# A change to a kernel

A Trainium2 kernel in raw Bass. Each change is traced through the code before it is run; then its result is given, and at the end why.

## The inputs

From the reference program:

~~~python
kernel_name = 'mk_prb_d1_jaxref_r8_79b53e'
~~~

The reference program's inputs, by name, type and shape:

~~~text
L0_attn_x: float32 [8, 256, 128]
L0_attn_norm_g: float32 [128]
L0_attn_norm_b: float32 [128]
L0_attn_Wq: float32 [128, 1024]
L0_attn_Wkv: float32 [128, 2048]
L0_attn_q_scale: float32 [64]
L0_attn_k_scale: float32 [64]
L0_attn_null_kv: float32 [16, 4, 64]
L0_attn_Wout: float32 [1024, 128]
L0_ffn_sg_w: float32 [256, 128]
L0_ffn_su_w: float32 [256, 128]
L0_ffn_sd_w: float32 [128, 256]
L0_ffn_router_w: float32 [8, 128]
L0_ffn_routing_bias: float32 [8]
L0_ffn_wg: float32 [8, 256, 128]
L0_ffn_wu: float32 [8, 256, 128]
L0_ffn_wd: float32 [8, 128, 256]
~~~

## The kernel

This version passes the check below. Parts that the changes do not touch are left out, as marked.

~~~python
from contextlib import ExitStack
import concourse.bass as bass
from concourse import mybir
F32 = mybir.dt.float32
F32R = mybir.dt.float32r
BF16 = mybir.dt.bfloat16
I32 = mybir.dt.int32
U32 = mybir.dt.uint32
ALU = mybir.AluOpType
ACT = mybir.ActivationFunctionType
AX = mybir.AxisListType
P = 128
BATCH, SEQ, DIM = 8, 256, 128
HEADS, DH, NNULL = 16, 64, 2
INNER = HEADS * DH
E, I, TOPK = 8, 256, 2
NT = BATCH * SEQ // P
TB = SEQ // P
PAIRS = HEADS // 2
K0 = NNULL + P
K1 = NNULL + SEQ
KS = K0 + K1
SIM_SCALE = 8.0
LN_EPS = 1e-5
L2_EPS2 = 1e-24
MASKED = -1e30
SLOPES = [2.0 ** (-0.5 * (h + 1)) for h in range(HEADS)]
SLOT_TILES = NT * TOPK + E - 1
SLOTS = SLOT_TILES * P
AHEAD = 5
DRAIN = 9
RX, RY, RH = 8, 4, 4
RP = 6
def build(nc, a, out):
    with ExitStack() as ctx:
        def sb(name, shape, dt=F32):
            return ctx.enter_context(nc.sbuf_tensor(name, shape, dt))
        def sem(name):
            return ctx.enter_context(nc.semaphore(name))
        bank = [ctx.enter_context(nc.psum_tensor(f"bank{i}", [P, 512], F32)) for i in range(8)]
        xg_dram = nc.dram_tensor("slot_x", [SLOTS, DIM], F32).ap()
        yg_dram = nc.dram_tensor("slot_y", [SLOTS, DIM], F32).ap()
# ... lines 43 to 56 left out
        unull = sb("unull", [96, DIM], F32R)
        wts = sb("wts", [P, NT, TOPK])
        slot = sb("slot", [P, NT, TOPK], I32)
        tile_expert = sb("tile_expert", [P, SLOT_TILES], I32)
        mhalf = sb("mhalf", [P, 64])
        rslope = sb("rslope", [P, HEADS])
        g_col, b_col = sb("g_col", [P, 1]), sb("b_col", [P, 1])
        arena_a = sb("arena_a", [P, HEADS * K1 + TB * INNER + PAIRS * SEQ])
        free_at = [0, NT * P, HEADS * K1, HEADS * K1 + NT * P]
        x_all, xc, sq0, xn1 = (arena_a[:, i:i + NT * P].rearrange("p (t d) -> p t d", d=DIM) for i in free_at)
        kT = arena_a[:, 0:PAIRS * K1].rearrange("p (c k) -> p c k", k=K1)
        qT = arena_a[:, HEADS * K1:HEADS * K1 + PAIRS * SEQ].rearrange("p (c q) -> p c q", q=SEQ)
        v = arena_a[:, HEADS * K1 + PAIRS * SEQ:HEADS * K1 + PAIRS * SEQ + TB * INNER].rearrange("p (t d) -> p t d", d=INNER)
        arena_b = sb("arena_b", [P, 11008])
        at = [0]
        def carve(n):
            at[0] += n
            return arena_b[:, at[0] - n:at[0]]
        raw_gu = carve(4 * E * P).rearrange("p (w g d) -> p w g d", w=2, d=DIM)
        raw_d = carve(E * I).rearrange("p (e i) -> p e i", i=I)
        raw_sgu = carve(4 * P).rearrange("p (w c d) -> p w c d", w=2, d=DIM)
        raw_sd = carve(I)
        raw_w = carve(3 * INNER)
        assert at[0] <= 11008
        at[0] = 0
        ktok = [carve(INNER) for _ in range(2)]
        qtok = [carve(INNER) for _ in range(2)]
        sqb = [carve(512) for _ in range(2)]
        loop_from = at[0]
        mth, mga = ([carve(I) for _ in range(2)] for _ in range(2))
        mh = [carve(I) for _ in range(RH)]
        mx_in = [carve(DIM) for _ in range(RX)]
        my = [carve(DIM) for _ in range(RY)]
        at[0] = loop_from
        sim = [carve(KS) for _ in range(2)]
        prob = carve(RP * KS).rearrange("p (h k) -> p h k", k=KS)
        th = carve(I)
        hs = carve(2 * I).rearrange("p (c q) -> p c q", q=SEQ)
        yT = carve(SEQ)
        xres = carve(TB * DIM).rearrange("p (t d) -> p t d", d=DIM)
        yg = carve(TB * TOPK * DIM).rearrange("p (t c d) -> p t c d", c=TOPK, d=DIM)
        z0, z1, z2 = (carve(TB * DIM).rearrange("p (t d) -> p t d", d=DIM) for _ in range(3))
        assert at[0] <= 11008
        probT = [sb(f"probT{i}", [P, 3 * P]) for i in range(2)]
        arena_r = sb("arena_r", [P, 2048], F32R)
        rt = [0]
        def carve_r(n):
            rt[0] += n
            return arena_r[:, rt[0] - n:rt[0]]
        xs1, xs2 = ([[carve_r(SEQ), carve_r(SEQ)]] for _ in range(2))
        mxT = [[carve_r(P), carve_r(P)] for _ in range(RH)]
        mhT = [sb(f"mhT{i}", [P, I]) for i in range(2)]
        rt[0] = 4 * SEQ
        for ring in (xs1, xs2):
            ring.append([carve_r(SEQ), carve_r(SEQ)])
        oT = [sb(f"oT{i}", [P, SEQ]) for i in range(2)]
        opair = bank[4][:, 0:SEQ]
        pnT = sb("pnT", [96, SEQ], F32R)
        pnull = sb("pnull", [P, TB, HEADS * NNULL])
        nmx = sb("nmx", [P, HEADS, TB])
        den = sb("den", [P, HEADS, TB])
        rden = sb("rden", [P, HEADS, TB])
        ssq = [sb(f"ssq{i}", [P, HEADS // 2]) for i in range(2)]
        ssm, rpow, rnorm = (sb(n, [P, 8, HEADS // 2]) for n in ("ssm", "rpow", "rnorm"))
        slot_now = sb("slot_now", [P, TB, TOPK], I32)
        w_now = sb("w_now", [P, TB, TOPK])
        rw_raw, rwT = sb("rw_raw", [E, DIM]), sb("rwT", [P, E + 1])
        rbias = sb("rbias", [P, E])
        scratch = sq0.rearrange("p t d -> p (t d)")
        at[0] = 0
        def three_d(n, m):
            at[0] += n * m
            return scratch[:, at[0] - n * m:at[0]].rearrange("p (n m) -> p n m", m=m)
        lg, lth, pr, top, place = (three_d(NT, E) for _ in range(5))
        oh, pick = ([three_d(NT, E) for _ in range(TOPK)] for _ in range(2))
        tot, incl, excl, off = (three_d(E, NT) for _ in range(4))
        cmp = three_d(SLOT_TILES, E)
        topi = sb("topi", [P, NT, 8], U32)
        topf = sb("topf", [P, NT, TOPK])
        lgs = sb("lgs", [P, NT, E])
        psum2, prec = sb("psum2", [P, NT]), sb("prec", [P, NT])
        iota_e, iota_s = sb("iota_e", [P, E]), sb("iota_s", [P, SLOT_TILES])
        ohs = sb("ohs", [P, NT, E], BF16)
        seg = sb("seg", [P, E, NT])
        ntile_i = sb("ntile_i", [P, E], I32)
        ntf, ntile, tend, tstart, base = (sb(n, [P, E]) for n in ("ntf", "ntile", "tend", "tstart", "base"))
        one8 = sb("one8", [P, E])
        slotf = sb("slotf", [P, NT, TOPK])
        tef, tef2 = sb("tef", [P, SLOT_TILES]), sb("tef2", [P, SLOT_TILES])
        xsum = [sb(f"xsum{i}", [P, NT]) for i in range(2)]
        nmean = [sb(f"nmean{i}", [P, NT]) for i in range(2)]
        vsum = [sb(f"vsum{i}", [P, NT]) for i in range(2)]
        var = [sb(f"var{i}", [P, NT]) for i in range(2)]
        rstd = [sb(f"rstd{i}", [P, NT]) for i in range(2)]
        qsc, ksc = sb("qsc", [P, 1]), sb("ksc", [P, 1])
        nraw = sb("nraw", [32, 2, DH])
        nsq, nss, nsm, nr = sb("nsq", [32, DH]), sb("nss", [32, 1]), sb("nsm", [32, 1]), sb("nr", [32, 1])
        nkT = sb("nkT", [P, HEADS * NNULL])
        nk2, nv2 = sb("nk2", [32, 2, DH]), sb("nv2", [32, 2, DH])
        nvT = probT[1][:, 0:PAIRS * 36]
        zeros = probT[0][:, 0:DIM]
        S = {n: sem(n) for n in [
            "x_in0", "x_in1", "rw_in", "small_in", "gu_in", "d_in", "w_in", "o_in", "zero_in",
            "consts", "poolc", "xc1_ready", "sq_ready", "var_ready", "rstd_ready", "xn1a_ready", "xn1b_ready", "xn2_ready",
            "nm2_ready", "pchain",
            "t_ps", "t_ev", "rw_ps", "rw_ev", "lg_ps", "lg_ready", "lth_ready", "ohs_ready", "rank_ps",
            "chain", "slots_ready", "scattered", "w_ps", "w_hi", "w_lo", "wraw_hi", "wraw_lo",
            "n_sm", "n_r", "n2_ready", "n_ps", "nvT_ready", "u_ps", "un_hi", "un_ready", "kdim_ready", "kt_null",
            "nvz",
            "m_xps", "m_xhi", "m_xlo", "m_gups", "m_th", "m_ga", "m_h", "m_hps", "m_hT", "m_yps", "m_yev",
            "xhi", "xlo", "ksq", "red", "ssm_ready", "pw", "r_ready", "kqn",
            "sh_th", "sh_a", "sh_h",
            "sps", "ttr", "exp", "rd", "pn", "ptps", "ptev_a", "ptev_d", "pvd", "oev", "oread",
            "pnc", "pn_hi", "pn_lo", "yev", "zc", "fin", "stored", "res_in", "gath", "passed", "now",
        ]}
        g = type("Sems", (), S)
        block = ctx.enter_context(nc.Block())
        m_in = [sem(f"m_in{r}") for r in range(RX)]
        filled = [sem(f"side{i}_filled") for i in range(2)]
        left = [sem(f"side{i}_left") for i in range(2)]
        m_out = [sem(f"m_out{r}") for r in range(RY)]
        def bc(ap, n):
            return ap.unsqueeze(2).to_broadcast([ap.shape[0], ap.shape[1], n])
        def front(ap, n):
            return ap.unsqueeze(1).to_broadcast([ap.shape[0], n, ap.shape[1]])
        def staged(st, lag):
            return st - lag if 0 <= st - lag < SLOT_TILES else None
        def uses(r, ring):
            return len(range(r, SLOT_TILES, ring))
        side = [bank[5], bank[7]]
        JOBS = [[(1, "next", "kq", 0, 1, 0), (2, "prev", "pn", 0, 0, 0), (4, "next", "kq", 0, 1, 1), (5, "next", "kq", 0, 0, 0),
                 (6, "next", "kq", 0, 0, 1), (7, "prev", "yt", 0, 0, 0), (8, "own", "v", 1, 0, 1), (11, "next", "kq", 1, 1, 1),
                 (12, "next", "kq", 1, 0, 0), (13, "next", "kq", 1, 0, 1), (14, "next", "v", 0, 0, 0), (15, "next", "v", 0, 0, 1)],
                [(0, "own", "tr", 1, 1, 0), (1, "own", "tr", 1, 1, 1), (2, "own", "tr", 1, 0, 0), (3, "own", "tr", 1, 0, 1),
                 (4, "own", "v", 1, 0, 0), (5, "own", "sh", 0, 0, 0), (7, "next", "kq", 1, 1, 0), (8, "own", "sh", 1, 0, 0),
                 (10, "next", "tr", 0, 1, 0), (11, "next", "tr", 0, 1, 1), (12, "next", "tr", 0, 0, 0), (13, "next", "tr", 0, 0, 1)]]
        FIRST_KQ = [[(0, "next", "kq", 0, 1, t), (1, "next", "kq", 0, 0, t), (2, "next", "kq", 1, 1, t), (3, "next", "kq", 1, 0, t)]
                    for t in range(TB)]
        READY = [[(0, "next", "tr", 0, 1, 0), (1, "next", "tr", 0, 0, 0), (2, "next", "v", 0, 0, 0)],
                 [(0, "next", "tr", 0, 1, 1), (1, "next", "tr", 0, 0, 1), (2, "next", "v", 0, 0, 1)]]
        PARTS = {"ahead": ("next",), "ready": ("next",), "first": ("next", "own"), "mid": ("next", "own", "prev"),
                 "last": ("own", "prev"), "drain": ("prev",)}
        def part_jobs(part, i):
            if part in ("ahead", "ready"):
                return (FIRST_KQ if part == "ahead" else READY)[i]
            return [job for job in JOBS[i] if job[1] in PARTS[part]]
        def count(part, i, until=HEADS):
            return sum(1 for job in part_jobs(part, i) if job[0] < until)
        def behind(part, b, s, lag):
            if s < lag:
                part, b, s = {"mid": "mid", "last": "mid", "drain": "last"}.get(part), b - 1, s + HEADS
            return [(part, b, job) for job in jobs(part, b, s - lag)] if part else []
# ... lines 209 to 226 left out
        def nth(c, w, t):
            return 4 * c + 2 * (1 - w) + t
        def head_at(part, s, lag):
            h = s - lag
            return h if (("own" if h >= 0 else "prev") in PARTS[part]) else None
        groups = [([raw_gu[:, w, 2 * e + c, :] for w in range(2) for c in range(2)],
                   [t[:, e, :] for t in egu], "gu") for e in range(E)]
# ... lines 234 to 238 left out
        EARLY = 4
        def splits(n):
            return sum(1 for _, dst, _ in groups[:n] if len(dst) == 2)
        def settled(eng):
            eng.sem_inc(g.passed, 1)
        @block.sync
        def _(sync):
# ... lines 246 to 260 left out
            sync.dma_start(wo[:], a["L0_attn_Wout"].rearrange("(c p) d -> p c d", p=P)).then_inc(g.o_in, 16)
            sync.wait_ge(g.scattered, 16 * NT * TOPK)
            sync.wait_ge(g.wraw_lo, 2)
            def experts():
                for st in range(SLOT_TILES + 7):
                    n = staged(st, 0)
                    if n is not None:
                        if n >= RX:
                            sync.wait_ge(g.m_xps, n - RX + 1)
                        sync.dma_start(mx_in[n % RX][:], xg_dram[n * P:(n + 1) * P, :]).then_inc(m_in[n % RX], 16)
                    n = staged(st, 7)
                    if n is not None:
                        sync.wait_ge(g.m_yev, n + 1)
                        sync.dma_start(yg_dram[n * P:(n + 1) * P, :], my[n % RY][:]).then_inc(m_out[n % RY], 16)
            experts()
            ov = out.rearrange("b (t p) d -> b p t d", p=P)
            xb = a["L0_attn_x"].rearrange("b (t p) d -> b p t d", p=P)
            for b in range(BATCH):
                sync.wait_ge(g.fin, b + 1)
                sync.dma_start(xres, xb[bass.ds(b, 1)].rearrange("a p t d -> p (a t) d")).then_inc(g.res_in, 16)
                sync.wait_ge(g.fin, b + 2)
                sync.dma_start(ov[bass.ds(b, 1)].rearrange("a p t d -> p (a t) d"), z2).then_inc(g.stored, 16)
            sync.wait_ge(g.stored, 16 * (BATCH + 1))
        @block.gpsimd
        def _(pool):
# ... lines 286 to 311 left out
            for half in range(2):
                tt = slice(half * NT // 2, (half + 1) * NT // 2)
                pool.wait_ge(g.var_ready, half + 1)
                gp.tensor_tensor(rstd[0][:, tt], var[0][:, tt], mhalf[:, tt], ALU.pow).then_inc(g.rstd_ready, 1)
            tt = slice(NT // 2, NT)
            pool.wait_ge(g.xc1_ready, 2)
            pool.wait_ge(g.rstd_ready, 2)
            gp.tensor_tensor(xn1[:, tt, :], xc[:, tt, :], bc(rstd[0][:, tt], DIM), ALU.mult).then_inc(g.xn1b_ready, 1)
            pool.wait_ge(g.nm2_ready, 1)
            gp.tensor_tensor(vsum[1][:], nmean[1][:], nmean[1][:], ALU.mult).then_inc(g.pchain, 1)
# ... lines 322 to 332 left out
            def scatter(n):
                pool.indirect_dma_start(xg_dram, bass.IndirectOffsetOnAxis(ap=slot[:, n // TOPK, n % TOPK:n % TOPK + 1], axis=0),
                                        xn1[:, n // TOPK, :], None).then_inc(g.scattered, 16)
            def norms(b, job):
                kind, c, w, t, i, n = job
# ... lines 338 to 350 left out
            def scale_by_norm(b, job):
                kind, c, w, t, i, n = job
                if kind == "kq":
                    j = nth(c, w, t)
                    pool.wait_ge(g.r_ready, 8 * (b + 1) + j + 1)
                    pool.wait_ge(left[i], n + 1)
                    rows = (qtok if w else ktok)[t][:, c * 512:(c + 1) * 512].rearrange("p (h d) -> p h d", d=DH)
                    gp.tensor_tensor(rows, rows, bc(rnorm[:, j, :], DH), ALU.mult).then_inc(g.kqn, 1)
            def split_for_queries(n):
                xs, cols = xs2[n % 2], bass.ds(n * SEQ, SEQ)
                gp.tensor_copy(xs[0], xn2T[:, cols]).then_inc(g.xhi, 1)
                pool.wait_ge(g.xhi, 2 * n + 1)
                gp.tensor_tensor(xs[1], xn2T[:, cols], xs[0].bitcast(F32), ALU.subtract).then_inc(g.xlo, 1)
            def entry(part, b, steps=range(HEADS)):
                whose = PARTS[part]
                nb = b + 1
                for s in steps:
                    if s == 0 and part == "first":
                        split_for_queries(1)
                    if s == 1 and "next" in whose and part != "ready":
                        for _, _, (kind, c, w, t, i, n) in (x for lag in range(1, HEADS) for x in behind(part, b, s, lag)):
                            if (kind, c) == ("sh", 1):
                                pool.wait_ge(filled[i], n + 1)
                        xs, cols = xs1[nb % 2], bass.ds(nb * SEQ, SEQ)
                        gp.tensor_copy(xs[0], xn1T[:, cols]).then_inc(g.xhi, 1)
                        pool.wait_ge(g.xhi, 2 * nb + 2)
                        gp.tensor_tensor(xs[1], xn1T[:, cols], xs[0].bitcast(F32), ALU.subtract).then_inc(g.xlo, 1)
                    h = head_at(part, s, 2)
                    for _, job_b, job in (behind(part, b, s, 1) if part != "ahead" else []):
                        norms(job_b, job)
                        scale_by_norm(job_b, job)
                    if h is not None and h % 2:
                        p = h // 2
                        pool.wait_ge(g.pn, TB * (HEADS * b + h + 1))
                        if p == 0 and part != "first":
                            pool.wait_ge(g.pn_hi, 2 * b)
                        settled(pool)
                        q = p % PAIRS
                        two = prob[:, (HEADS * b + h) % RP - 1:(HEADS * b + h) % RP + 1, :]
                        for t, c0 in ((0, 0), (1, K0)):
                            gp.tensor_copy(pnull[:, t, 4 * q:4 * q + 4].rearrange("p (h n) -> p h n", n=2),
                                           two[:, :, c0:c0 + NNULL]).then_inc(g.pnc, 1)
                    if s == 3 and "next" in whose and nb + 1 < BATCH:
                        for _, _, (kind, c, w, t, i, n) in (x for lag in range(1, HEADS) for x in behind(part, b, s, lag)):
                            if (kind, c, w, t) == ("kq", 1, 1, 1) and part != "first":
                                pool.wait_ge(filled[i], n + 1)
                        split_for_queries(nb + 1)
                    if s == 10 and "own" in whose:
                        pool.wait_ge(g.fin, b + 1)
                        settled(pool)
                        gp.tensor_copy(slot_now[:], slot[:, bass.ds(b * TB, TB), :]).then_inc(g.now, 1)
                        gp.tensor_copy(w_now[:], wts[:, bass.ds(b * TB, TB), :]).then_inc(g.now, 1)
                        pool.wait_ge(g.now, 2 * b + 2)
                        settled(pool)
                        for t in range(TB):
                            for c in range(TOPK):
                                pool.indirect_dma_start(yg[:, t, c, :], None, yg_dram,
                                                        bass.IndirectOffsetOnAxis(ap=slot_now[:, t, c:c + 1], axis=0)
                                                        ).then_inc(g.gath, 16)
            for n in range(NT * TOPK):
                if n == 8:
                    pool.wait_ge(g.n_sm, 1)
                    gp.tensor_tensor(nr[:], nsm[:], mhalf[0:32, 0:1], ALU.pow).then_inc(g.n_r, 1)
                scatter(n)
            for s in range(AHEAD):
                for _, job_b, job in behind("ahead", -1, s, 1):
                    norms(job_b, job)
                    scale_by_norm(job_b, job)
            for r in range(RY):
                pool.wait_ge(m_out[r], 16 * uses(r, RY))
            entry("first", 0)
            for b in range(1, BATCH - 1):
                entry("mid", b)
            entry("last", BATCH - 1)
            entry("drain", BATCH, range(DRAIN))
        @block.scalar
        def _(act):
            sc = nc.scalar
            act.dma_start(rw_raw[:], a["L0_ffn_router_w"]).then_inc(g.rw_in, 16)
            col = [("L0_attn_norm_g", g_col[:]), ("L0_attn_norm_b", b_col[:])]
            col += [(f"L0_attn_{w}_scale", t[r:r + DH, :]) for w, t in (("q", qsc), ("k", ksc)) for r in (0, DH)]
            act.dma_start(rbias[:], a["L0_ffn_routing_bias"].rearrange("(o e) -> o e", o=1).to_broadcast([P, E])).then_inc(g.small_in, 16)
            for n, t in col:
                act.dma_start(t, a[n].rearrange("(p o) -> p o", o=1)).then_inc(g.small_in, 16)
            act.dma_start(nraw[:], a["L0_attn_null_kv"].rearrange("h (n w) d -> (h n) w d", w=2)).then_inc(g.small_in, 16)
            def split_group(n):
                srcs, dst, _ = groups[n]
                if len(dst) == 1:
                    return
                w = len(srcs) * P
                act.wait_ge(g.w_ps, n + 1)
                sc.activation(dst[0], bank[n % EARLY][:, 0:w], ACT.Copy).then_inc(g.w_hi, 1)
            def squares(half):
                tt = slice(half * NT // 2, (half + 1) * NT // 2)
                act.wait_ge(g.xc1_ready, half + 1)
                sc.activation(sq0[:, tt, :], xc[:, tt, :], ACT.Square).then_inc(g.sq_ready, 1)
            def turned_out(i):
                act.wait_ge(g.t_ps, i + 1)
                cols = slice(i % 4 * 512, (i % 4 + 1) * 512)
                ps = bank[4 + i % 2][:]
                if i < 8:
                    sc.activation((xn2T if i < 4 else xn1T)[:, cols], ps, ACT.Copy).then_inc(g.t_ev, 1)
                else:
                    sc.activation(xn2T[:, cols], ps, ACT.Identity, scale=g_col[:, 0:1], bias=b_col[:, 0:1]).then_inc(g.t_ev, 1)
# ... lines 455 to 486 left out
            def nulls():
                act.wait_ge(g.u_ps, 1)
                for r in (0, 32):
                    sc.activation(unull[r:r + 32, :], bank[6][0:32, 320:320 + DIM], ACT.Copy).then_inc(g.un_hi, 1)
                for half in range(2):
                    r = slice(half * DH, half * DH + DH)
                    sc.activation(kT[r, :, 0:NNULL],
                                  nkT[r, :].rearrange("p (q c) -> p q c", c=4)[:, :, 2 * half:2 * half + 2],
                                  ACT.Copy).then_inc(g.kt_null, 1)
            def side_out(part, b, job):
# ... lines 497 to 506 left out
                if kind == "tr":
                    if c == 0 and part != "ready":
                        act.wait_ge(g.sps, HEADS * b + HEADS // 2)
                    if c == 1 and part != "first":
                        act.wait_ge(g.sps, HEADS * b)
                    tt = slice(t * P, (t + 1) * P)
                    if w == 0:
                        ins = sc.activation(kT[:, 4 * c:4 * c + 4, NNULL + t * P:NNULL + (t + 1) * P],
                                            side[i][:].rearrange("p (q k) -> p q k", k=P), ACT.Copy,
                                            scale=kdim[:, 0:1])
                    else:
                        ins = sc.activation(qT[:, 4 * c:4 * c + 4, tt],
                                            side[i][:].rearrange("p (q k) -> p q k", k=P), ACT.Copy)
                    ins.then_inc(left[i], 1)
                if kind == "v":
                    if part == "ready":
                        act.wait_ge(g.scattered, 16 * NT * TOPK)
                    if c == 0 and part != "ready":
                        act.wait_ge(g.pvd, PAIRS * b + PAIRS // 2)
                    if c == 1 and part != "first":
                        act.wait_ge(g.pvd, PAIRS * b)
                    sc.activation(v[:, t, c * 512:(c + 1) * 512], side[i][:], ACT.Copy).then_inc(left[i], 1)
# ... lines 529 to 532 left out
                if kind == "pn":
                    for r in (0, 64):
                        sc.activation(pnT[r:r + 32, :], side[i][0:32, 0:SEQ], ACT.Copy).then_inc(g.pn_hi, 1)
            def entry(part, b, steps=range(HEADS)):
                whose = PARTS[part]
                nb = b + 1
                for s in steps:
                    h = head_at(part, s, 5)
                    if h is not None and h % 2:
                        p = h // 2
                        act.wait_ge(g.pvd, PAIRS * b + p + 1)
# ... lines 544 to 548 left out
                    h = head_at(part, s, 3)
                    if h is not None and h % 2 == 1:
                        act.wait_ge(g.ptps, HEADS * b + h + 1)
                        if part != "first" or h >= 2:
                            act.wait_ge(g.pvd, PAIRS * b + h // 2)
                        sc.activation(probT[1][:], bank[3][:, 0:3 * P], ACT.Copy).then_inc(g.ptev_a, 1)
                    if s == 6 and "prev" in whose:
                        act.wait_ge(g.oread, PAIRS * b)
                        act.wait_ge(g.fin, b)
                        sc.activation(yT, bank[6][:, 0:SEQ], ACT.Copy).then_inc(g.yev, 1)
                    h = head_at(part, s, 1)
                    if h is not None:
                        if part != "first" or h >= RP:
                            act.wait_ge(g.ptps, HEADS * b + h - RP + 1)
                            act.wait_ge(g.pnc, 2 * (PAIRS * b + (h - RP) // 2 + 1))
                        act.wait_ge(g.ttr, TB * (HEADS * b + h + 1))
                        for t, c in ((0, slice(0, K0)), (1, slice(K0, KS))):
                            sc.activation(prob[:, (HEADS * b + h) % RP, c], sim[h % 2][:, c], ACT.Exp, scale=-1.0,
# ... lines 567 to 606 left out
        def _(dve):
            ve = nc.vector
            chain = [0]
            def link(ins):
                chain[0] += 1
                ins.then_inc(g.chain, 1)
                dve.wait_ge(g.chain, chain[0])
            def split_group(n):
                srcs, dst, _ = groups[n]
                w = len(srcs) * P
                if len(dst) == 1:
                    dve.wait_ge(g.w_ps, n + 1)
                    ve.tensor_copy(dst[0], bank[n % EARLY][:, 0:w]).then_inc(g.w_lo, 1)
                    return
                dve.wait_ge(g.w_hi, splits(n + 1))
                ve.tensor_tensor(dst[1], bank[n % EARLY][:, 0:w], dst[0].bitcast(F32), ALU.subtract).then_inc(g.w_lo, 1)
            for half, arrived in ((0, g.x_in0), (1, g.x_in1)):
                tt = slice(half * NT // 2, (half + 1) * NT // 2)
                dve.wait_ge(arrived, 16)
                link(ve.reduce_sum(xsum[0][:, tt], x_all[:, tt, :], AX.X))
                link(ve.tensor_scalar(nmean[0][:, tt], xsum[0][:, tt], -1.0 / DIM, None, ALU.mult))
                ve.tensor_tensor(xc[:, tt, :], x_all[:, tt, :], bc(nmean[0][:, tt], DIM), ALU.add).then_inc(g.xc1_ready, 1)
            for half in range(2):
                tt = slice(half * NT // 2, (half + 1) * NT // 2)
                dve.wait_ge(g.sq_ready, half + 1)
                link(ve.reduce_sum(vsum[0][:, tt], sq0[:, tt, :], AX.X))
                ve.tensor_scalar(var[0][:, tt], vsum[0][:, tt], 1.0 / DIM, LN_EPS, ALU.mult, ALU.add).then_inc(g.var_ready, 1)
            dve.wait_ge(g.rstd_ready, 1)
            dve.wait_ge(g.xc1_ready, 2)
            tt = slice(0, NT // 2)
            ve.tensor_tensor(xn1[:, tt, :], xc[:, tt, :], bc(rstd[0][:, tt], DIM), ALU.mult).then_inc(g.xn1a_ready, 1)
            dve.wait_ge(g.rstd_ready, 2)
            dve.wait_ge(g.lg_ps, 4)
# ... lines 640 to 652 left out
            link(last)
            link(ve.tensor_copy(topf[:], topi[:, :, 0:TOPK]))
            ve.tensor_tensor(psum2[:], top[:, :, 0], top[:, :, 1], ALU.add)
            dve.wait_ge(g.consts, 3)
            for c in range(TOPK):
                last = ve.tensor_tensor(oh[c], front(iota_e[:], NT), bc(topf[:, :, c], E), ALU.is_equal)
            link(last)
            ve.tensor_tensor(ohs[:], oh[0], oh[1], ALU.add).then_inc(g.ohs_ready, 1)
            link(ve.reciprocal(prec[:], psum2[:]))
            link(ve.tensor_tensor(wts[:], top[:, :, 0:TOPK], bc(prec[:], TOPK), ALU.mult))
            dve.wait_ge(g.rank_ps, 1)
            link(ve.tensor_copy(tot, bank[6][:, P:2 * P].rearrange("p (t e) -> p e t", e=E)))
# ... lines 665 to 674 left out
            link(ve.tensor_tensor(place, bank[6][:, 0:P].rearrange("p (t e) -> p t e", e=E),
                                  off.rearrange("p e t -> p t e"), ALU.add))
            for c in range(TOPK):
                link(ve.tensor_tensor(pick[c], oh[c], place, ALU.mult))
                link(ve.reduce_sum(slotf[:, :, c], pick[c], AX.X))
            ve.tensor_copy(slot[:], slotf[:]).then_inc(g.slots_ready, 1)
            link(ve.tensor_tensor(cmp, bc(iota_s[:], E), front(tstart[:], SLOT_TILES), ALU.is_ge))
            link(ve.reduce_sum(tef[:], cmp, AX.X))
# ... lines 683 to 708 left out
            dve.wait_ge(g.n_r, 1)
            for i in range(2):
                ve.tensor_scalar(nk2[:, i, :], nraw[:, 0, :], nr[:, 0:1], None, ALU.mult).then_inc(g.n2_ready, 1)
            def nulls():
                dve.wait_ge(g.un_hi, 2)
                ve.tensor_tensor(unull[64:96, :], bank[6][0:32, 320:320 + DIM], unull[0:32, :].bitcast(F32),
                                 ALU.subtract).then_inc(g.un_ready, 1)
            dve.sem_inc(g.fin, 1)
            dve.sem_inc(g.stored, 16)
            def side_out(part, b, job):
                kind, c, w, t, i, n = job
                nb = b + 1
                if kind == "sh":
                    dve.wait_ge(g.sh_th, 2 * b + c + 1)
                    ve.scalar_tensor_tensor(out=th, in0=th, scalar=1.0, in1=side[i][:, 0:SEQ],
                                            op0=ALU.add, op1=ALU.mult).then_inc(g.sh_a, 1)
                    dve.wait_ge(g.sh_a, 2 * b + c + 1)
                    ve.scalar_tensor_tensor(out=hs[:, c, :], in0=th, scalar=0.5, in1=side[i][:, SEQ:2 * SEQ],
                                            op0=ALU.mult, op1=ALU.mult).then_inc(g.sh_h, 1)
                    dve.wait_ge(g.sh_h, 2 * b + c + 1)
                    dve.sem_inc(left[i], 1)
                if kind == "pn":
                    dve.wait_ge(g.pn_hi, 2 * b)
                    ve.tensor_tensor(pnT[32:64, :], side[i][0:32, 0:SEQ], pnT[0:32, :].bitcast(F32),
                                     ALU.subtract).then_inc(g.pn_lo, 1)
                    dve.wait_ge(g.pn_lo, b)
                    dve.sem_inc(left[i], 1)
                if kind == "yt":
                    dve.wait_ge(filled[i], n + 1)
                    dve.wait_ge(g.res_in, 16 * b)
                    dve.wait_ge(g.gath, 16 * TB * TOPK * b)
                    dve.wait_ge(g.stored, 16 * b)
                    ve.tensor_tensor(z0, side[i][:, 0:SEQ].rearrange("p (t d) -> p t d", d=DIM), xres,
                                     ALU.add).then_inc(g.zc, 1)
                    for k, (src, dst) in enumerate(((z0, z1), (z1, z2))):
                        dve.wait_ge(g.zc, 2 * b - 1 + k)
                        if k == 0:
                            dve.sem_inc(left[i], 1)
                        for tt in range(TB):
                            ins = ve.scalar_tensor_tensor(out=dst[:, tt, :], in0=yg[:, tt, k, :],
                                                          scalar=w_now[:, tt, k:k + 1], in1=src[:, tt, :],
                                                          op0=ALU.mult, op1=ALU.add)
                        ins.then_inc(g.zc if k == 0 else g.fin, 1)
                if kind == "kq":
                    j = nth(c, w, t)
                    dve.wait_ge(g.ksq, 8 * nb + j + 1)
                    ve.reduce_sum(ssq[j % 2][:], sqb[j % 2].rearrange("p (h d) -> p h d", d=DH), AX.X).then_inc(g.red, 1)
                    dve.wait_ge(g.red, 8 * nb + j + 1)
                    if part != "ahead":
                        dve.wait_ge(g.r_ready, 8 * nb + j - 7)
                    ve.tensor_scalar(ssm[:, j, :], ssq[j % 2][:], L2_EPS2, None, ALU.max).then_inc(g.ssm_ready, 1)
            def row_maxima(part, b, s):
                h = head_at(part, s, 0)
                if h is not None:
                    dve.wait_ge(g.sps, HEADS * b + h + 1)
                    if part != "first" or h >= 2:
                        dve.wait_ge(g.exp, TB * (HEADS * b + h - 1))
                    settled(dve)
                    for t, c in ((0, slice(0, K0)), (1, slice(K0, KS))):
                        ve.tensor_tensor_reduce(out=sim[h % 2][:, c], in0=bank[h % 2][:, c], in1=bias[:, c],
                                                scale=-SLOPES[h], scalar=3e38, op0=ALU.add, op1=ALU.min,
                                                accum_out=nmx[:, h, t:t + 1]).then_inc(g.ttr, 1)
            def entry(part, b, steps=range(HEADS)):
                whose = PARTS[part]
                nb = b + 1
                for s in steps:
                    h = head_at(part, s, 2)
                    if h is not None:
                        dve.wait_ge(g.exp, TB * (HEADS * b + h + 1))
                        ve.reciprocal(rden[:, h % HEADS, :], den[:, h % HEADS, :]).then_inc(g.rd, 1)
                        dve.wait_ge(g.rd, HEADS * b + h + 1)
# ... lines 780 to 785 left out
                    for job in behind(part, b, s, 1):
                        side_out(*job)
                    if h is not None and h % 2 == 0:
                        dve.wait_ge(g.ptps, HEADS * b + h + 1)
                        if part != "first" or h >= 2:
# ... lines 791 to 825 left out
        def _(pe):
            te = nc.tensor
            def three(dst, lhs, rhs, first, last):
                te.matmul(dst, lhs[0], rhs[0], start=first, stop=False)
                te.matmul(dst, lhs[1], rhs[0], start=False, stop=False)
                return te.matmul(dst, lhs[0], rhs[1], start=False, stop=last)
            def transpose_group(n):
                srcs, _, _ = groups[n]
                if n == 0:
                    pe.wait_ge(g.gu_in, 32)
                if n == E:
                    pe.wait_ge(g.d_in, 64)
                if n >= EARLY:
                    pe.wait_ge(g.w_lo, n - EARLY + 1)
                for i, src in enumerate(srcs):
                    ins = te.transpose(bank[n % EARLY][:, i * P:(i + 1) * P], src, ident[:])
                ins.then_inc(g.w_ps, 1)
            pe.wait_ge(g.consts, 5)
            pe.wait_ge(g.rw_in, 16)
            te.transpose(bank[7][:, 0:E], rw_raw[:], ident[0:E, 0:E]).then_inc(g.rw_ps, 1)
            def tokens_turned(i):
                if i >= 2:
                    pe.wait_ge(g.t_ev, i - 1)
                src = (xc, xn1, x_all)[i // 4]
                for j in range(4):
                    ins = te.transpose(bank[4 + i % 2][:, j * P:(j + 1) * P], src[:, 4 * (i % 4) + j, :], ident[:])
                ins.then_inc(g.t_ps, 1)
            def logits(i):
                pe.wait_ge(g.t_ev, i + 1)
                for k in range(4 * i, 4 * i + 4):
                    ins = te.matmul(bank[6][:, k * (E + 1):(k + 1) * (E + 1)], xn2T[:, k * P:(k + 1) * P], rwT[:],
                                    start=True, stop=True)
                ins.then_inc(g.lg_ps, 1)
# ... lines 859 to 889 left out
            def nulls():
                pe.wait_ge(g.nvT_ready, 3)
                pe.wait_ge(g.o_in, 16)
                for p in range(PAIRS):
                    ins = te.matmul(bank[6][0:32, 320:320 + DIM], nvT[:, 32 * p:32 * p + 32], wo[:, p, :],
                                    start=p == 0, stop=p == PAIRS - 1)
                ins.then_inc(g.u_ps, 1)
            pe.wait_ge(g.w_lo, len(groups))
            pe.wait_ge(g.wraw_lo, 2)
            def side_job(job, b):
                kind, c, w, t, i, n = job
                nb = b + 1
                tt = slice(t * P, (t + 1) * P)
                if n > 0:
                    pe.wait_ge(left[i], n)
                if kind == "kq":
                    pe.wait_ge(g.xlo, 2 if isinstance(b, int) and b < 0 else 2 * nb + 2 - w)
                    ins = three(side[i][:], [x[:, tt] for x in (xs2 if w else xs1)[nb % 2]],
                                [x[:, c * 512:(c + 1) * 512] for x in (wq if w else wkv)], True, True)
                if kind == "tr":
                    src = (qtok if w else ktok)[t]
                    pe.wait_ge(g.kqn, 8 * (b if c else nb) + nth(c, w, t) + 1)
                    for q in range(4):
                        p = 4 * c + q
                        ins = te.transpose(side[i][:, q * P:(q + 1) * P], src[:, p * P:(p + 1) * P], ident[:])
                if kind == "v":
                    pe.wait_ge(g.xlo, 2 * (b if c else nb) + 2)
                    ins = three(side[i][:], [x[:, tt] for x in xs1[(b if c else nb) % 2]],
                                [x[:, INNER + c * 512:INNER + (c + 1) * 512] for x in wkv], True, True)
                if kind == "sh":
# ... lines 920 to 923 left out
                if kind == "pn":
                    pe.wait_ge(g.pnc, 2 * PAIRS * b)
                    for k in range(TB):
                        ins = te.transpose(side[i][0:32, k * P:(k + 1) * P], pnull[:, k, :], ident[:])
                if kind == "yt":
                    pe.wait_ge(g.yev, b)
                    for k in range(TB):
                        ins = te.transpose(side[i][:, k * P:(k + 1) * P], yT[:, k * P:(k + 1) * P], ident[:])
                ins.then_inc(filled[i], 1)
            def entry(part, b, steps=range(HEADS)):
                whose = PARTS[part]
                for s in steps:
                    todo = jobs(part, b, s)
                    h = head_at(part, s, 4)
                    if h is not None and h % 2:
                        p = h // 2
                        if part != "first" or p >= 1:
# ... lines 941 to 949 left out
                    if h is not None:
                        pe.wait_ge(g.pn, TB * (HEADS * b + h + 1))
                        if part != "first" or h >= 2:
                            pe.wait_ge(g.ptev_a if h % 2 else g.ptev_d, PAIRS * b + h // 2)
# ... lines 954 to 956 left out
                    h = head_at(part, s, 0)
                    if h is not None and h % 2 == 0:
                        if part != "first" or h >= 2:
                            pe.wait_ge(g.ttr, TB * (HEADS * b + h))
                        for q0, c0, c1 in ((0, 0, K0), (P, K0, KS)):
                            for half in range(2):
# ... lines 963 to 966 left out
                    for job in todo:
                        side_job(job, b)
                    if s == 5 and "prev" in whose:
                        pe.wait_ge(g.pn_lo, b)
                        te.matmul(bank[6][:, 0:SEQ], unull[:], pnT[:], start=False, stop=False)
                    h = head_at(part, s, 6)
                    if h is not None and h % 2:
                        p = h // 2
                        if p == 0 and part != "first":
                            pe.wait_ge(g.yev, b)
                        pe.wait_ge(g.oev, PAIRS * b + p + 1)
                        te.matmul(bank[6][:, 0:SEQ], wo[:, p % PAIRS, :], oT[p % 2][:], start=p == 0,
                                  stop=p == -1).then_inc(g.oread, 1)
                    if s == 13 and "own" in whose:
                        pe.wait_ge(g.sh_h, 2 * b + 2)
                        for c in range(2):
# ... lines 983 to 990 left out
            def expert_of(n):
                return pe.value_load(tile_expert[0:1, bass.ds(n, 1)], min_val=0, max_val=E - 1)
            def experts():
                e_of = {0: expert_of(0)}
                for st in range(SLOT_TILES + 5):
# ... lines 996 to 1010 left out
                    if n is not None:
                        pe.wait_ge(g.m_xlo, n + 1)
                        if n >= 2:
                            pe.wait_ge(g.m_h, n - 1)
                        w = [t[:, bass.ds(e_of[n], 1), :].rearrange("p o n -> p (o n)") for t in egu]
                        three(bank[2 + n % 2][:], mxT[n % RH], w, True, True).then_inc(g.m_gups, 1)
                        if n + 1 < SLOT_TILES:
# ... lines 1018 to 1039 left out
_INS = ['L0_attn_x', 'L0_attn_norm_g', 'L0_attn_norm_b', 'L0_attn_Wq', 'L0_attn_Wkv', 'L0_attn_q_scale',
        'L0_attn_k_scale', 'L0_attn_null_kv', 'L0_attn_Wout', 'L0_ffn_sg_w', 'L0_ffn_su_w', 'L0_ffn_sd_w',
        'L0_ffn_router_w', 'L0_ffn_routing_bias', 'L0_ffn_wg', 'L0_ffn_wu', 'L0_ffn_wd']
def kernel(**inputs):
# ... lines 1044 to 1049 left out
    for name in _INS:
        a = _np.ascontiguousarray(inputs[name])
        arrays[f"in_{name}_dram"] = a
        args[name] = nc.dram_tensor(f"in_{name}_dram", a.shape, _mybir.dt.from_np(a.dtype), kind="ExternalInput").ap()
    out = nc.dram_tensor("out_0_dram", inputs['L0_attn_x'].shape, _mybir.dt.float32, kind="ExternalOutput").ap()
# ... lines 1055 to 1058 left out
~~~

## The check

Each version is built for the chip and then run in the instruction-level simulator with its race detector on. The run must end, and the outputs must be finite and agree with the reference within bounds. A version can fail by a data race, a semaphore race, a deadlock, NaN or inf, wrong values, a read of memory that it has not written, or a refusal by the build. The simulator fills memory that was never written with NaN and refuses most reads of bytes that still belong to an earlier tile. The race detector takes semaphore waits and drains, with what follows from them, as order. Queue order serves between TensorE's matmuls and transposes, except in the row-tile case below; on another engine it does not order a compute instruction's write after an earlier compute instruction's read, whatever the distance. It also counts as data races, when nothing orders them, two engines on one PSUM bank and 32-partition quadrant, reads included; two matmuls from different row tiles of one tiling mode into one bank and quadrant; and two Pool instructions in which different Q7 cores both read or both write the same 16 partitions, the cores being counted from each operand's start partition. A wait on an engine's compute instruction covers its earlier compute instructions. Most reads of SBUF or PSUM bytes last written under another tensor's name are refused, padding included.

## Change 1, to the kernel above

~~~diff
--- before.py
+++ after.py
@@ -94,7 +94,8 @@
         hs = carve(2 * I).rearrange("p (c q) -> p c q", q=SEQ)
         yT = carve(SEQ)
         xres = carve(TB * DIM).rearrange("p (t d) -> p t d", d=DIM)
-        yg = carve(TB * TOPK * DIM).rearrange("p (t c d) -> p t c d", c=TOPK, d=DIM)
+        yg = [carve(TB * TOPK * DIM).rearrange("p (t c d) -> p t c d", c=TOPK, d=DIM),
+              sb("yg_odd", [P, TB, TOPK, DIM])]
         z0, z1, z2 = (carve(TB * DIM).rearrange("p (t d) -> p t d", d=DIM) for _ in range(3))
         assert at[0] <= 11008
         probT = [sb(f"probT{i}", [P, 3 * P]) for i in range(2)]
@@ -118,8 +119,8 @@
         rden = sb("rden", [P, HEADS, TB])
         ssq = [sb(f"ssq{i}", [P, HEADS // 2]) for i in range(2)]
         ssm, rpow, rnorm = (sb(n, [P, 8, HEADS // 2]) for n in ("ssm", "rpow", "rnorm"))
-        slot_now = sb("slot_now", [P, TB, TOPK], I32)
-        w_now = sb("w_now", [P, TB, TOPK])
+        slot_now = [sb(f"slot_now{i}", [P, TB, TOPK], I32) for i in range(2)]
+        w_now = [sb(f"w_now{i}", [P, TB, TOPK]) for i in range(2)]
         rw_raw, rwT = sb("rw_raw", [E, DIM]), sb("rwT", [P, E + 1])
         rbias = sb("rbias", [P, E])
         scratch = sq0.rearrange("p t d -> p (t d)")
@@ -167,13 +168,14 @@
             "xhi", "xlo", "ksq", "red", "ssm_ready", "pw", "r_ready", "kqn",
             "sh_th", "sh_a", "sh_h",
             "sps", "ttr", "exp", "rd", "pn", "ptps", "ptev_a", "ptev_d", "pvd", "oev", "oread",
-            "pnc", "pn_hi", "pn_lo", "yev", "zc", "fin", "stored", "res_in", "gath", "passed", "now",
+            "pnc", "pn_hi", "pn_lo", "yev", "zc", "fin", "stored", "res_in", "passed", "now",
         ]}
         g = type("Sems", (), S)
         block = ctx.enter_context(nc.Block())
         m_in = [sem(f"m_in{r}") for r in range(RX)]
         filled = [sem(f"side{i}_filled") for i in range(2)]
         left = [sem(f"side{i}_left") for i in range(2)]
+        gath = [sem(f"gath{i}") for i in range(2)]
         m_out = [sem(f"m_out{r}") for r in range(RY)]
         def bc(ap, n):
             return ap.unsqueeze(2).to_broadcast([ap.shape[0], ap.shape[1], n])
@@ -395,18 +397,16 @@
                             if (kind, c, w, t) == ("kq", 1, 1, 1) and part != "first":
                                 pool.wait_ge(filled[i], n + 1)
                         split_for_queries(nb + 1)
-                    if s == 10 and "own" in whose:
-                        pool.wait_ge(g.fin, b + 1)
-                        settled(pool)
-                        gp.tensor_copy(slot_now[:], slot[:, bass.ds(b * TB, TB), :]).then_inc(g.now, 1)
-                        gp.tensor_copy(w_now[:], wts[:, bass.ds(b * TB, TB), :]).then_inc(g.now, 1)
+                    if s == 6 and "own" in whose:
+                        pool.wait_ge(g.fin, b)
+                        gp.tensor_copy(slot_now[b % 2][:], slot[:, bass.ds(b * TB, TB), :]).then_inc(g.now, 1)
+                        gp.tensor_copy(w_now[b % 2][:], wts[:, bass.ds(b * TB, TB), :]).then_inc(g.now, 1)
                         pool.wait_ge(g.now, 2 * b + 2)
-                        settled(pool)
                         for t in range(TB):
                             for c in range(TOPK):
-                                pool.indirect_dma_start(yg[:, t, c, :], None, yg_dram,
-                                                        bass.IndirectOffsetOnAxis(ap=slot_now[:, t, c:c + 1], axis=0)
-                                                        ).then_inc(g.gath, 16)
+                                pool.indirect_dma_start(yg[b % 2][:, t, c, :], None, yg_dram,
+                                                        bass.IndirectOffsetOnAxis(ap=slot_now[b % 2][:, t, c:c + 1], axis=0)
+                                                        ).then_inc(gath[b % 2], 16)
             for n in range(NT * TOPK):
                 if n == 8:
                     pool.wait_ge(g.n_sm, 1)
@@ -736,7 +736,7 @@
                 if kind == "yt":
                     dve.wait_ge(filled[i], n + 1)
                     dve.wait_ge(g.res_in, 16 * b)
-                    dve.wait_ge(g.gath, 16 * TB * TOPK * b)
+                    dve.wait_ge(gath[(b - 1) % 2], 16 * TB * TOPK * ((b - 1) // 2 + 1))
                     dve.wait_ge(g.stored, 16 * b)
                     ve.tensor_tensor(z0, side[i][:, 0:SEQ].rearrange("p (t d) -> p t d", d=DIM), xres,
                                      ALU.add).then_inc(g.zc, 1)
@@ -745,8 +745,8 @@
                         if k == 0:
                             dve.sem_inc(left[i], 1)
                         for tt in range(TB):
-                            ins = ve.scalar_tensor_tensor(out=dst[:, tt, :], in0=yg[:, tt, k, :],
-                                                          scalar=w_now[:, tt, k:k + 1], in1=src[:, tt, :],
+                            ins = ve.scalar_tensor_tensor(out=dst[:, tt, :], in0=yg[(b - 1) % 2][:, tt, k, :],
+                                                          scalar=w_now[(b - 1) % 2][:, tt, k:k + 1], in1=src[:, tt, :],
                                                           op0=ALU.mult, op1=ALU.add)
                         ins.then_inc(g.zc if k == 0 else g.fin, 1)
                 if kind == "kq":
~~~

### Trace

1. Hunks in the diff's order.
   - `yg` becomes a list: the old carve of `arena_b`, and a new tensor `yg_odd` [128, 2, 2, 128].
   - `slot_now` and `w_now` become lists of two small tensors.
   - `gath` leaves the names of `g`; two semaphores `gath0` and `gath1` are made after the block.
   - In Pool's `entry`, copies and gathers move from `s == 10` to `s == 6`. The wait becomes `g.fin >= b` instead of `b + 1`, two `settled(pool)` lines go, and operands and semaphore take the index `b % 2`.
   - In DVE's "yt" job the wait names `gath[(b - 1) % 2]`, and `yg` and `w_now` take the index `(b - 1) % 2`.

2. Layout. The first entry of `yg` still carves 2*2*128 = 512 words at the old place, so `z0, z1, z2` do not move. By count, `loop_from` is 2048 + 2048 + 1024 = 5120. `sim` ends at 5896, `prob` at 8224, `th` at 8480, `hs` at 8992, `yT` at 9248, `xres` at 9504, `yg[0]` at 10016 and the z buffers at 10784. That is below 11008. New space is about 2 KiB per partition; declarations among the left-out lines prevent a total, so the sum is skipped. The Trainium skill's SBUF page gives about 208 KiB usable, and the large printed arenas come to about 83 KiB.

3. What does `g.fin` count? DVE does `dve.sem_inc(g.fin, 1)` once. Each "yt" job's last instruction then raises it once, through `ins.then_inc(g.zc if k == 0 else g.fin, 1)`. "yt" in entry b closes batch b-1, so it takes `fin` from b to b+1. In entry b, `fin >= b` therefore means batch b-2 is closed; `b + 1` meant batch b-1.

4. Is one batch less enough for `yg`? Entry 0 writes `yg[0]`, entry 1 writes `yg_odd`, entry 2 writes `yg[0]` again. The readers of batch 0 run in "yt" of entry 1 and take `fin` to 2; entry 2 waits for 2. In the middle, entry 5 writes `yg_odd` and waits for 5, reached by "yt" of entry 4, which read batch 3 from `yg_odd`. Last, entry 7 waits for 7, reached after batch 5 was read. The increment sits on the second `tt` instruction of k = 1, and a wait on it covers the earlier reads, k = 0 included. The reuse is ordered.

5. Do `slot_now` and `w_now` have the same protection? `w_now[b % 2]` was last read by the two products of batch b-2, before that `fin`. `slot_now[b % 2]` was last read by the gathers of batch b-2. "yt" waited for their full completion before raising `fin`. Closed by `pool.wait_ge(g.fin, b)`.

6. The first trip has `fin >= 0`, which holds nothing back. Words 9504 to 9983 of `arena_b` also belong to `raw_w` (6912 to 9984), which the weight splitting read. Could the gather of batch 0 overwrite it early? Pool earlier runs `pool.wait_ge(m_out[r], 16 * uses(r, RY))` for every r. Those DMAs are issued by sync after `sync.wait_ge(g.wraw_lo, 2)`. The splitting lines are left out, but that same wait is what lets `mx_in` and other expert buffers overwrite `raw_w`. The old `fin >= 1` is not needed for this. The same `m_out` waits prove that all rows of `yg_dram` have landed before any gather.

7. New names: `yg_odd[:, t, c, :]` is written for all four (t, c) by the gathers of batch 1. It is read at `b = 2` after `gath[1] >= 64`. `slot_now` and `w_now` are copied whole before their readers. Pool waits for `g.now >= 2 * b + 2`, both copies of this batch and all earlier ones, before the indirect DMAs. `w_now` reaches DVE because the gathers that raise `gath` are issued after that wait. No unwritten byte is read.

8. Semaphore values. Four DMAs of 16 give 64 per batch. At `b = 1`, `gath[0] >= 64*(0 + 1)` is batch 0. At `b = 2`, `gath[1] >= 64`. At `b = 5`, `gath[0] >= 64*3` is batches 0, 2 and 4. At `b = 8`, `gath[1] >= 64*4` is batches 1, 3, 5 and 7. The DMA page of the Trainium skill warns that DMAs in flight sharing a semaphore can fill a count early. Here batch b+2 cannot increment until `fin >= b + 2`, which follows DVE's wait for all of batch b. Only the full total of the four is tested. With gathers of two neighbouring batches now in flight together, the split of the semaphore is what keeps the wait sound.

9. Can the earlier step close a cycle? Pool in entry b at step 6 waits for "yt" of entry b-1, which DVE runs at step 8 of that entry. That "yt" needs the gathers of batch b-2, issued by Pool in entry b-2. Its other waits on work outside DVE (`filled`, `res_in`, `stored`) belong to PE work of entry b-1, to a DMA sync issues after the previous `fin`, and to the previous store. None asks for Pool's step 6 of entry b. The old wait at step 10 asked for more.

10. Does anything later on Pool live on the removed `fin >= b + 1`? Null copies carry `pn` and `pn_hi`. Scaling carries `r_ready` and `left`. The `xs1` and `xs2` splits carry `filled`. `norms` is partly left out, so its waits cannot be read here. The same function also runs at steps 2 to 8, before the old wait, and the printed `scale_by_norm` that follows each call waits for `r_ready` of that job. No printed access loses its order.

11. The removed `settled(pool)` only raises `g.passed`, which no printed line waits on. Does the first indirect DMA still stand behind the copies? `pool.wait_ge(g.now, 2 * b + 2)` stays directly before them. It is Pool's own semaphore wait, which the GPSIMD page requires before a Pool instruction that reads partitions a different Q7 core wrote in the preceding Pool instruction. DVE's "yt" likewise issues two products after a bare wait on `zc`.

12. Weighing: the riskiest new access is the gather into `yg[b % 2]` while "yt" of batch b-1 may be running. It touches the other buffer, and batch b-2 is closed by `pool.wait_ge(g.fin, b)`. The counts on `gath` agree on first, middle and last trips. The remaining doubt lies in left-out lines. The forecast is a pass.

Verdict before the run: it passes the check (chance of passing: 88 in 100).

### Result

The version passed the check. It also gave the right result on a Trainium2 chip.

## Why change 1 passed

A near version failed with a semaphore race:

~~~text
SemaphoreRace: DVE (I-4298) waits for semaphore $189 gath >= 64, which can be met by Pool (I-505) (incremented it to 16), Pool (I-508) (incremented it to 32), Pool (I-511) (incremented it to 48), Pool (I-514) (incremented it to 64) and also by Pool (I-508) (incremented it to 32), Pool (I-511) (incremented it to 48), Pool (I-514) (incremented it to 64), Pool (I-610) (incremented it to 80): on hardware the wait may pass after either.
~~~

From that version to this one:

~~~diff
--- before.py
+++ after.py
@@ -169,5 +169,5 @@
             "sh_th", "sh_a", "sh_h",
             "sps", "ttr", "exp", "rd", "pn", "ptps", "ptev_a", "ptev_d", "pvd", "oev", "oread",
-            "pnc", "pn_hi", "pn_lo", "yev", "zc", "fin", "stored", "res_in", "gath", "passed", "now",
+            "pnc", "pn_hi", "pn_lo", "yev", "zc", "fin", "stored", "res_in", "passed", "now",
         ]}
         g = type("Sems", (), S)
@@ -176,4 +176,5 @@
         filled = [sem(f"side{i}_filled") for i in range(2)]
         left = [sem(f"side{i}_left") for i in range(2)]
+        gath = [sem(f"gath{i}") for i in range(2)]
         m_out = [sem(f"m_out{r}") for r in range(RY)]
         def bc(ap, n):
@@ -406,5 +407,5 @@
                                 pool.indirect_dma_start(yg[b % 2][:, t, c, :], None, yg_dram,
                                                         bass.IndirectOffsetOnAxis(ap=slot_now[b % 2][:, t, c:c + 1], axis=0)
-                                                        ).then_inc(g.gath, 16)
+                                                        ).then_inc(gath[b % 2], 16)
             for n in range(NT * TOPK):
                 if n == 8:
@@ -736,5 +737,5 @@
                     dve.wait_ge(filled[i], n + 1)
                     dve.wait_ge(g.res_in, 16 * b)
-                    dve.wait_ge(g.gath, 16 * TB * TOPK * b)
+                    dve.wait_ge(gath[(b - 1) % 2], 16 * TB * TOPK * ((b - 1) // 2 + 1))
                     dve.wait_ge(g.stored, 16 * b)
                     ve.tensor_tensor(z0, side[i][:, 0:SEQ].rearrange("p (t d) -> p t d", d=DIM), xres,
~~~

The place most easily broken is the gathers' semaphore. Pool now issues batch b's gathers after `pool.wait_ge(g.fin, b)`, which closes only batch b-2, so gathers of two neighbouring batches can be in flight together. With one semaphore, DVE's wait for batch 0 at 64 could be met by three of its four gathers plus one of batch 1. The message says exactly this: `gath >= 64` can be met by Pool I-505, I-508, I-511, I-514, and also by I-508, I-511, I-514 and I-610, the last likely batch 1's first gather.

`.then_inc(gath[b % 2], 16)` removes that. A semaphore now takes increments of batches of one parity, and batch b+2 is issued only after `fin >= b + 2`, which follows DVE's `dve.wait_ge(gath[(b - 1) % 2], 16 * TB * TOPK * ((b - 1) // 2 + 1))` for batch b. At each wait only the full 64 per batch can meet the value.

The message says that the wait may pass after either set of gathers. The DMA page of the Trainium skill gives the rule against it: one semaphore per in-flight slot, since the engines that carry a DMA finish independently and a later DMA's early completions can fill the count. In the kernel before the change, `pool.wait_ge(g.fin, b + 1)` kept neighbouring batches apart, so one semaphore sufficed.

The trace in hindsight. The forecast was right. Step 8 decided it: it names the early fill from a neighbouring batch and closes it by the split semaphore and `fin`, which is what the near version's message shows. Steps 3 to 5 carry the buffer reuse. The counts recompute: 64 per batch, 192 at `b = 5`, 256 at `b = 8`, and the carve ends at 10784. Step 6 rested partly on the left-out splitting lines, step 10 on the left-out part of `norms`, and step 2 left the full space total open; the pass settles these doubts for the check, and the chip run gave the right result.

To carry over. When a change lets DMAs of two successive batches be in flight together, check that each wait's count cannot be filled by the later batch's increments, for instance by one semaphore per buffer slot with reuse held behind the consumer.
